# A change to a kernel

A Trainium2 kernel in raw Bass. Each change is traced through the code before it is run; then its result is given, and at the end why.

## The inputs

From the reference program:

~~~python
kernel_name = 'mk_seq_preln_d1_jaxref_r2_58f5d5'
~~~

The reference program's inputs, by name, type and shape:

~~~text
L0_attn_hidden_states: float32 [4, 1024, 1024]
L0_attn_Wq: float32 [1024, 1024]
L0_attn_bq: float32 [1024]
L0_attn_Wk: float32 [1024, 1024]
L0_attn_bk: float32 [1024]
L0_attn_Wv: float32 [1024, 1024]
L0_attn_bv: float32 [1024]
L0_ffn_weight: float32 [1024, 1024]
L0_ffn_scale_weight: float32 [1024]
L0_ffn_bias: float32 [1024]
~~~

## The kernel

This version passes the check below. Parts that the changes do not touch are left out, as marked.

~~~python
from contextlib import ExitStack
import concourse.bass as bass
from concourse import mybir
F32 = mybir.dt.float32
F32R = mybir.dt.float32r
U32 = mybir.dt.uint32
ALU = mybir.AluOpType
ACT = mybir.ActivationFunctionType
AX = mybir.AxisListType
P = 128
BATCH, SEQ, HID, HEADS = 4, 1024, 1024, 16
HD = HID // HEADS
PAIRS = HEADS // 2
KC = HID // P
TILES = SEQ // P
HALF = 512
BLK = 128
STEPS = SEQ // (2 * BLK)
TOPK = 64
EPS = 1e-5
SLICES = 3 * PAIRS
BUFS = SLICES // 2
EVENTS = STEPS + 1
MISC = 4
ROUNDS = BATCH + 1
NEWTON = 3
ROOT_GUESS = 0x5F3759DF
LN_LINKS = 5 + 3 * NEWTON
SKIP = float(1 << 20)
ROWS = BATCH * SEQ * HEADS
TOKENS = BATCH * SEQ
OUT_TILES = TOKENS // P
TOP_STEPS = 3 * (TOPK // 8)
# ... lines 34 to 42 stand in the diff
    out_tiles = out.rearrange("n (t p) c -> (n t) p c", p=P)
    with ExitStack() as ctx:
        def sb(name, shape, dt=F32):
            return ctx.enter_context(nc.sbuf_tensor(name, shape, dt))
# ... lines 47 to 53 stand in the diff
        qT_cur = sb("qT_cur", [P, SEQ])
        q_nat = sb("q_nat", [P, TILES, P])
        q_sq = sb("q_sq", [P, SEQ // 2])
        qT_hi, qT_lo = sb("qT_hi", [P, SEQ], F32R), sb("qT_lo", [P, SEQ], F32R)
        kT_hi, kT_lo = sb("kT_hi", [P, SEQ], F32R), sb("kT_lo", [P, SEQ], F32R)
        vT = sb("vT", [P, SEQ])
# ... lines 60 to 80 stand in the diff
        idx_eq, idx_dup = sb("idx_eq", [HALF_HEADS, 2, TOPK - 2]), sb("idx_dup", [HALF_HEADS, 2])
        idx_row, idx_dst, idx_skip = (sb(name, [HALF_HEADS, TOPK]) for name in ("idx_row", "idx_dst", "idx_skip"))
        idx_out = sb("idx_out", [HALF_HEADS, 2, TOPK], U32)
        row_base, batch_base = sb("row_base", [HALF_HEADS, 2]), sb("batch_base", [P, 1])
# ... lines 85 to 91 left out
        pv_sum = sb("pv_sum", [P, 2, 4, HD])
# ... lines 93 to 100 stand in the diff
        turn = ctx.enter_context(nc.psum_tensor("turn", [P, 1024], F32))
        pv = ctx.enter_context(nc.psum_tensor("pv", [P, 512], F32))
        misc = ctx.enter_context(nc.psum_tensor("misc", [P, 512], F32))
        score4 = score[:, :].rearrange("p (g k) -> p g k", g=4)
        const_in = sem("const_in"); bias_in = sem("bias_in"); ident_zero = sem("ident_zero"); ident_set = sem("ident_set")
        base_set = sem("base_set"); pad_zero = sem("pad_zero"); edge_zero = sem("edge_zero")
        raw_in = [sem(f"raw_in{b}") for b in range(2)]
# ... lines 108 to 117 stand in the diff
        proj_done = [sem(f"proj_done{h}") for h in range(2)]
        proj_free = [sem(f"proj_free{h}") for h in range(2)]
        qT_set = [sem(f"qT_set{h}") for h in range(2)]
        q_turned = [sem(f"q_turned{h}") for h in range(2)]
# ... lines 122 to 125 left out
        top_step = sem("top_step"); idx_set = sem("idx_set"); idx_dma = sem("idx_dma"); idx_cols_in = sem("idx_cols_in")
# ... lines 127 to 129 left out
        scored = sem("scored"); max_set = sem("max_set"); exp_set = sem("exp_set")
# ... lines 131 to 139 left out
        h_set = sem("h_set"); hb_set = sem("hb_set"); lin_done = [sem(f"lin_done{h}") for h in range(2)]
# ... lines 141 to 151 left out
        def tile_tokens(j):
# ... lines 153 to 160 stand in the diff
        proj_banks, turn_banks = [proj[:, h, :] for h in range(2)], [turn[:, h * 512:h * 512 + 512] for h in range(2)]
        passed = sem("passed")
        def apart(eng):
            eng.sem_inc(passed, 1)
        block = ctx.enter_context(nc.Block())
        @block.sync
        def _(sp):
# ... lines 168 to 179 stand in the diff
                sp.wait_ge(w_split[b], count + 1)
                sp.dma_start(w_raw[b][:, :], wstream[i % SLICES]).then_inc(raw_in[b], 16)
            def store_ctx(n, hp, s):
# ... lines 183 to 195 stand in the diff
                    sp.dma_start(w_raw[0][:, :], next_slices[0]).then_inc(raw_in[0], 16)
                store_ctx(n, hp, 0)
                store_ctx(n, hp, 1)
                if next_slices:
                    sp.wait_ge(w_split[1], n * BUFS + PAIRS // 2 + 3 + hp)
                    sp.dma_start(w_raw[1][:, :], next_slices[1]).then_inc(raw_in[1], 16)
                store_ctx(n, hp, 2)
                store_ctx(n, hp, 3)
# ... lines 204 to 212 stand in the diff
                            load_slice(n, i + 4)
# ... lines 214 to 225 stand in the diff
            for i in range(2, 4):
                load_slice(0, i)
            with sp.Fori(0, BATCH - 1) as n:
# ... lines 229 to 235 stand in the diff
                    sp.wait_ge(h_set, 2 * j + b + 1)
                    apart(sp)
# ... lines 238 to 251 left out
        def _(pool):
# ... lines 253 to 282 left out
            def normalise(n, hp, s):
                u = n * PAIRS + hp
                pool.wait_ge(inv_set, u * EVENTS + s + 1)
                pool.wait_ge(pv_free, u * EVENTS + s + 2)
                pool.wait_ge(ctx_stored[s % 2], u * (16 * STEPS // 2) + 16 * (s // 2) + 16)
                pool.tensor_tensor(ctx_out[:, s % 2].rearrange("p b h d -> p h b d"),
                                   pv_sum[:, s % 2].rearrange("p (h b) d -> p h b d", h=2),
                                   row_inv[:, 4 * s:4 * s + 4].rearrange("p (h b) -> p h b", h=2).unsqueeze(3)
                                   .broadcast_to([P, 2, 2, HD]),
                                   ALU.mult).then_inc(ctx_set, 1)
# ... lines 293 to 306 left out
            def gather(n, half):
# ... lines 308 to 311 left out
                apart(pool)
                for hp in range(half * HALF_PAIRS, (half + 1) * HALF_PAIRS):
# ... lines 314 to 327 stand in the diff
                store_rows(n, 0)
# ... lines 329 to 332 left out
                with pool.Fori(0, HALF_PAIRS) as hp:
                    unit(n, hp)
                store_rows(n, 1)
# ... lines 336 to 344 stand in the diff
                for b in range(2):
                    pool.wait_ge(ctx_stored[b], (n + 1) * (16 * PAIRS * STEPS // 2) + 16)
# ... lines 347 to 371 left out
        def _(pe):
# ... lines 373 to 391 left out
            def project_pair(first, count, b, half, part):
# ... lines 393 to 396 left out
                mm = project(b, half, b, part)
# ... lines 398 to 404 stand in the diff
                        pe.wait_ge(xT_set, 2 * (t - 2) + h + 1)
                    for k in range(KC // 2):
# ... lines 407 to 423 stand in the diff
                    last = pe.transpose(turn[:, h * 512 + t * P:h * 512 + t * P + P],
                                        qT_cur[:, h * HALF + t * P:h * HALF + t * P + P], ident[:, :])
                last.then_inc(q_turned[h], 1)
# ... lines 427 to 433 left out
            def turn_early_q(n, hp, h):
                pe.wait_ge(proj_free[hp], n * SLICES + h + 2)
                if hp == 0:
                    pe.wait_ge(pT_set, n * (2 * PAIRS * EVENTS))
                else:
                    pe.wait_ge(q_nat_set[h], n * PAIRS + hp)
# ... lines 440 to 446 stand in the diff
                project_half(n, 2 * j, 1)
# ... lines 448 to 499 left out
            def turn_v(u, g, first):
                if g == 0:
                    pe.wait_ge(proj_free[0], first + 3)
                else:
                    pe.wait_ge(m_set, u * MISC + g)
                apart(pe)
                for j, col in V_GROUPS[g]:
                    a, z = tile_tokens(j)
# ... lines 508 to 514 stand in the diff
                pe.wait_ge(m_set, u * MISC + 4)
                for qs, ks, first, stop in ((gq_hi, kT_hi, True, False), (gq_lo, kT_hi, False, False),
# ... lines 517 to 538 left out
            def attend(n, hp, following=True, last=False):
# ... lines 540 to 552 left out
                scores(u, 1, first)
# ... lines 554 to 564 stand in the diff
                part(3)
# ... lines 566 to 576 left out
            def opening_q(b, half, part):
# ... lines 578 to 589 stand in the diff
                project_q(n, 3)
                for part in range(2):
                    project_pair(n * SLICES + PAIRS, n * BUFS + PAIRS // 2, 1, 0, part)
                project_pair(n * SLICES + PAIRS, n * BUFS + PAIRS // 2, 0, 1, 0)
                turn_norms(n, 1)
# ... lines 595 to 600 stand in the diff
            for t in range(FIRST + 1):
# ... lines 602 to 609 left out
# ... lines 610 to 618 stand in the diff
                    pe.wait_ge(lin_set, t)
                for k in range(KC):
                    mm = pe.transpose(turn[:, k * P:k * P + P], x_norm[:, b, k * P:k * P + P], ident[:, :])
                mm.then_inc(lin_turned, 1)
# ... lines 623 to 644 left out
        def _(act):
# ... lines 646 to 650 left out
            def first_hi(t):
                bank = (score_banks, turn_banks)[t % 2]
                for h in range(2):
# ... lines 654 to 677 stand in the diff
                apart(act)
# ... lines 679 to 685 stand in the diff
                act.wait_ge(q_squared[h], n * PAIRS + hp + 1)
                act.wait_ge(q_stored[h], n * (16 * PAIRS) + hp * 16 + 16)
                act.copy(q_nat[:, 4 * h:4 * h + 4, :].rearrange("p t d -> p (t d)"),
                         turn[:, h * 512:h * 512 + 512]).then_inc(q_nat_set[h], 1)
# ... lines 690 to 710 left out
            def k_hi_out(n, hp, h):
                act.wait_ge(proj_done[1], n * SLICES + PAIRS + 2 * hp + h + 1)
                apart(act)
                act.activation(kT_hi[:, h * HALF:h * HALF + HALF], proj[:, 1, :], ACT.Identity,
                               bias=bk_c[:, bass.ds(hp, 1)]).then_inc(k_hi_set[h], 1)
# ... lines 716 to 754 left out
            def attend(n, hp, following=True, early=False, last=False):
                u = n * PAIRS + hp
                def out(b, h):
                    if last:
                        if following:
                            early_q_out(n + 1, b, h)
                    elif b == 0:
# ... lines 762 to 804 stand in the diff
                for hp in range(2):
                    for h in range(2):
                        q_nat_out(n, hp, h)
                q_pairs_out(n, 1)
# ... lines 809 to 816 stand in the diff
                    attend(n, hp)
                attend(n, PAIRS - 2, early=True)
# ... lines 819 to 825 stand in the diff
            with act.Fori(0, BATCH - 1) as n:
# ... lines 827 to 844 left out
        def _(dve):
# ... lines 846 to 861 left out
            def link_of(steps, links, between=None):
                def link(ins):
                    links[0] += 1
                    ins.then_inc(ln_step, 1)
                    if between is not None:
# ... lines 867 to 878 stand in the diff
                                                                                      ln_sq, ln_less))
                dve.wait_ge(ln_step, steps + 1)
                apart(dve)
                for i in range(at, at + size):
                    last = dve.bn_aggr(ln_mv[:, i, :], ln_stats[:, i, :, :].rearrange("p a b -> p (a b)"))
                link(last)
                dve.tensor_scalar(minus_half, ln_mv[:, at:at + size, 1], EPS, -0.5, ALU.add, ALU.mult)
                link(dve.tensor_scalar(var, ln_mv[:, at:at + size, 1], EPS, None, ALU.add))
                link(dve.tensor_scalar(bits, var.bitcast(U32), 1, None, ALU.logical_shift_right))
                link(dve.tensor_scalar(rstd.bitcast(U32), bits, -1.0, float(ROOT_GUESS), ALU.mult, ALU.add))
                for _ in range(NEWTON):
                    link(dve.tensor_tensor(sq, rstd, rstd, ALU.mult))
# ... lines 891 to 924 stand in the diff
                    dve.wait_ge(xT_hi_set, 2 * t + h + 1)
# ... lines 926 to 938 stand in the diff
                dve.tensor_tensor(q_sq[:, :], src, src, ALU.mult).then_inc(q_squared[h], 1)
                dve.wait_ge(q_squared[h], n * PAIRS + hp + 2)
                dve.tensor_reduce(norms[:, 4 * h:4 * h + 4, bass.ds(2 * hp, 2)],
                                  q_sq[:, :].rearrange("p (t h d) -> p t h d", h=2, d=HD),
# ... lines 943 to 949 stand in the diff
                                         ALU.mult, ALU.subtract).then_inc(q_split, 1)
            def k_lo_out(n, hp, h):
                tok = slice(h * HALF, h * HALF + HALF)
                dve.wait_ge(k_hi_set[h], n * PAIRS + hp + 1)
                dve.scalar_tensor_tensor(kT_lo[:, tok], proj[:, 1, :], bk_c[:, bass.ds(hp, 1)],
                                         kT_hi[:, tok].bitcast(F32), ALU.add, ALU.subtract).then_inc(proj_free[1], 1)
# ... lines 956 to 1048 left out
            def g_out(n, u, hp):
                dve.wait_ge(pv_lo_set, u * EVENTS + EVENTS)
                dve.tensor_tensor(g_sum[0:64, :], pv4[0:64, 0, 0:HD], pv_lo[0:64, 0, :], ALU.add)
                dve.tensor_tensor(g_sum[64:P, :], pv4[64:P, 1, 0:HD], pv_lo[64:P, 0, :], ALU.add).then_inc(pv_free, 1)
# ... lines 1053 to 1122 stand in the diff
            def early_lo(k):
                if k % 3 == 0 and k < 3 * FIRST:
                    first_lo(k // 3 - 1)
            for t in range(FIRST):
# ... lines 1127 to 1133 stand in the diff
            first_normalise(FIRST)
            first_lo(FIRST - 1)
            for t in range(FIRST + 1, TILES):
# ... lines 1137 to 1148 stand in the diff
                        r = 4 * (j - PAIRS // 4) + i
                        for step in range(3 * r, 3 * r + 3):
                            top_find(n, 0, step)
                split_q(n * PAIRS, 0)
                top_rows(n, 0)
                k_lo_out(n, 0, 0)
                top_find(n, 1, 0)
# ... lines 1156 to 1178 stand in the diff
                normalise(lin_h[:, b, :], x_norm[:, b, :], 0, ln_set)
# ... lines 1180 to 1205 left out
def kernel(**inputs):
# ... lines 1207 to 1212 left out
    def columns(v):
        return np.ascontiguousarray(np.asarray(v).reshape(-1, P).T)
# ... lines 1215 to 1225 stand in the diff
    for name, a in arrays.items():
# ... lines 1227 to 1231 left out
~~~

## The check

Each version is built for the chip and then run in the instruction-level simulator with its race detector on. The run must end, and the outputs must be finite and agree with the reference within bounds. A version can fail by a data race, a semaphore race, a deadlock, NaN or inf, wrong values, a read of memory that it has not written, or a refusal by the build. The simulator fills memory that was never written with NaN and refuses most reads of bytes that still belong to an earlier tile.

## Change 1, to the kernel above

~~~diff
--- before.py
+++ after.py
@@ -34,9 +34,10 @@
 TOP_LINKS = TOP_STEPS + 5
 HALF_HEADS = HEADS // 2
 HALF_PAIRS = PAIRS // 2
-def build(nc, rows_in, wstream, bq, bk, bv, scale_ffn, bias_ffn, out):
+def build(nc, rows_in, cols_in, wstream, bq, bk, bv, scale_ffn, bias_ffn, out):
     q_rows = nc.dram_tensor("q_rows", (SEQ * HEADS, HD), F32, kind="Internal").ap()
     ctx_rows = nc.dram_tensor("ctx_rows", (ROWS, HD), F32, kind="Internal").ap()
+    stat_rows = nc.dram_tensor("stat_rows", (BATCH, 2, SEQ), F32, kind="Internal").ap()
     idx_dram = nc.dram_tensor("idx_dram", (BATCH, 2 * HEADS * TOPK), U32, kind="Internal").ap()
     q_tiles = q_rows.rearrange("(t p h) d -> p t (h d)", p=P, h=HEADS)
     ctx_tiles = ctx_rows.rearrange("(t p h) d -> p t (h d)", p=P, h=HEADS)
@@ -47,7 +48,7 @@
         def sem(name):
             return ctx.enter_context(nc.semaphore(name))
         xT_hi, xT_lo = sb("xT_hi", [P, KC, SEQ], F32R), sb("xT_lo", [P, KC, SEQ], F32R)
-        q_store = sb("q_store", [P, TILES + 2, SEQ])
+        q_store = sb("q_store", [P, PAIRS, SEQ])
         w_raw = [sb(f"w_raw{b}", [P, KC * P]) for b in range(2)]
         w_hi = [sb(f"w_hi{b}", [P, KC * P], F32R) for b in range(2)]
         w_lo = [sb(f"w_lo{b}", [P, KC * P], F32R) for b in range(2)]
@@ -60,21 +61,18 @@
         v_nat = sb("v_nat", [P, TILES + 1, 2, P], F32R)
         probs = sb("probs", [P, SEQ])
         pT_hi, pT_lo = sb("pT_hi", [P, SEQ + P], F32R), sb("pT_lo", [P, SEQ + P], F32R)
-        x_norm = sb("x_norm", [P, 2, HID])
+        x_buf, x_norm = sb("x_buf", [P, 2, HID]), sb("x_norm", [P, 2, HID])
         ident = sb("ident", [P, P])
         bq_c, bk_c, bv_c = sb("bq_c", [P, PAIRS]), sb("bk_c", [P, PAIRS]), sb("bv_c", [P, PAIRS])
-        scale_c = sb("scale_c", [P, KC])
         bias_b = sb("bias_b", [P, HID])
         ln_stats, ln_mv = sb("ln_stats", [P, TILES, 2, 6]), sb("ln_mv", [P, TILES, 2])
         ln_var, ln_bits = sb("ln_var", [P, TILES]), sb("ln_bits", [P, TILES], U32)
         ln_rstd, ln_sq, ln_less = (sb(name, [P, TILES]) for name in ("ln_rstd", "ln_sq", "ln_less"))
         ln_minus_half = sb("ln_minus_half", [P, TILES])
-        ln_scale = sb("ln_scale", [P, 1])
-        is_weight, zero_c = sb("is_weight", [P, 1], U32), sb("zero_c", [P, 1])
+        zero_c = sb("zero_c", [P, 1])
         norms = sb("norms", [P, TILES, HEADS])
         norm_rows = x_norm[0:HALF_HEADS, :, :]
-        last_rows, xn_row = q_store[:, 0, :], q_store[:, TILES + 1, :]
-        x_buf = [last_rows, xn_row]
+        mean_b, rstd_b = x_norm[:, 0, :], x_norm[:, 1, :]
         top_val = sb("top_val", [HALF_HEADS, 8])
         top_idx = sb("top_idx", [HALF_HEADS, TOPK], U32)
         idx_f = sb("idx_f", [HALF_HEADS, TOPK])
@@ -93,8 +91,8 @@
         ctx_out = sb("ctx_out", [P, 2, 2, 2, HD])
         g_sum = sb("g_sum", [P, HD])
         g_ctx = sb("g_ctx", [P, PAIRS, HD])
-        lin_c, lin_h = q_store[:, 1:3, :], q_store[:, 3:5, :]
-        lin_hb, lin_o = q_store[:, 5:7, :], q_store[:, 7:9, :]
+        lin_c, lin_h = q_store[:, 0:2, :], q_store[:, 2:4, :]
+        lin_hb, lin_o = q_store[:, 4:6, :], q_store[:, 6:8, :]
         xlT_hi, xlT_lo = [kT_hi, qT_hi], [kT_lo, qT_lo]
         proj = ctx.enter_context(nc.psum_tensor("proj", [P, 2, 512], F32))
         score = ctx.enter_context(nc.psum_tensor("score", [P, 1024], F32))
@@ -108,10 +106,11 @@
         w_hi_set = sem("w_hi_set")
         w_split = [sem(f"w_split{b}") for b in range(2)]
         first_in = [sem(f"first_in{b}") for b in range(4)]
-        rows_loaded = sem("rows_loaded")
-        weight_set = sem("weight_set")
+        rows_loaded = [sem(f"rows_loaded{b}") for b in range(2)]
+        rows_seen = sem("rows_seen"); stat_set = sem("stat_set"); stat_out = sem("stat_out"); stat_in = sem("stat_in")
+        col_in = sem("col_in"); last_col_in = sem("last_col_in"); col_centred = sem("col_centred"); col_scaled = sem("col_scaled")
         ln_step = sem("ln_step"); xn_set = sem("xn_set")
-        x_turned = sem("x_turned"); row_out = sem("row_out")
+        x_turned = sem("x_turned")
         xT_hi_set = sem("xT_hi_set"); xT_set = sem("xT_set")
         lin_in = [sem(f"lin_in{b}") for b in range(2)]
         ln_set = sem("ln_set"); lin_turned = sem("lin_turned"); lin_hi_set = sem("lin_hi_set"); lin_set = sem("lin_set")
@@ -153,8 +152,12 @@
             return max(0, P * j - 64), min(SEQ, P * j + 64)
         V_GROUPS = [[(0, 0), (8, 128), (1, 256), (2, 384)], [(3, 0), (4, 128), (5, 256), (6, 384)], [(7, 0)]]
         V_PIECES = [[(64, 0, TILES, 2, 0), (P, 1, 1, 2, 256)], [(P, 3, 1, 4, 0)], [(P, 7, 1, 1, 0)]]
-        ROW_ORDER = [TILES - 1] + list(range(TILES - 1))
-        EARLY_ROWS, LATE_ROWS = (1, 2, 3, 4), (5, 6, 0)
+        COLS = list(range(KC - 3)) + [KC - 1, KC - 3, KC - 2]
+        SCALE_AT = {(5, 3): (0,), (5, 4): (1, 2), (5, 6): (3, 4), (6, 0): (5,), (6, 1): (6,), (6, 3): (7,)}
+        LO_AT = {(6, 5): (0, 1), (6, 6): (2, 3, 4, 5, 6, 7), (7, 1): (0, 1, 2), (7, 2): (3, 4, 5), (7, 3): (6, 7)}
+        HI_AT = {(6, 4): (0, 1), (6, 5): (2, 3), (6, 6): (4, 5, 6, 7), (7, 0): (0, 1, 2), (7, 1): (3, 4, 5), (7, 2): (6, 7)}
+        def column(k):
+            return x_buf[:, 1, :] if k == KC - 1 else q_store[:, k, :]
         X_COUNT = 2 * TILES
         score_banks = [score[:, h * 512:h * 512 + 512] for h in range(2)]
         FIRST = TILES // 2
@@ -168,12 +171,13 @@
             for b in range(2):
                 sp.sem_inc(q_stored[b], 16)
                 sp.sem_inc(o_stored[b], 16)
+            sp.sem_inc(col_in, 16)
             for t in range(TILES):
                 if t >= 4:
                     sp.wait_ge(first_in[t % 4], 16)
-                sp.dma_start(q_store[:, t + 1, :], rows_in[t]).then_inc(first_in[t % 4], 16)
+                sp.dma_start(q_store[:, t, :], rows_in[t]).then_inc(first_in[t % 4], 16)
                 if t == 1:
-                    for dst, src in ((bq_c, bq), (bk_c, bk), (bv_c, bv), (scale_c, scale_ffn)):
+                    for dst, src in ((bq_c, bq), (bk_c, bk), (bv_c, bv)):
                         sp.dma_start(dst[:, :], src).then_inc(const_in, 16)
             def load_slice(n, i):
                 b, count = i % 2, n * BUFS + i // 2
@@ -183,13 +187,36 @@
                 sp.wait_ge(ctx_set, n * (PAIRS * STEPS) + hp * STEPS + s + 1 + STEPS)
                 sp.dma_start(ctx_tiles[:, bass.ds(n * TILES + 2 * s, 2), bass.ds(hp * P, P)],
                              ctx_out[:, s % 2].rearrange("p b h d -> p b (h d)")).then_inc(ctx_stored[s % 2], 16)
-            def load_rows(n, hp):
-                sp.wait_ge(q_split, n * PAIRS + hp + 1)
+            def load_rows(n, j):
+                for b in range(2):
+                    if not (isinstance(j, int) and j == 0):
+                        sp.wait_ge(rows_seen, n * TILES + 2 * j + b - 1)
+                    apart(sp)
+                    sp.dma_start(x_buf[:, b, :], rows_in[n * TILES + 2 * j + b + TILES]).then_inc(rows_loaded[b], 16)
+            def load_column(n, k):
+                sp.wait_ge(q_split, n * PAIRS + k + 1)
                 apart(sp)
-                sp.wait_ge(rows_loaded, n * (16 * TILES) + 16 * hp + 16)
+                sp.wait_ge(col_in, n * (16 * (KC - 1)) + 16 * k + 16)
                 apart(sp)
-                sp.dma_start(q_store[:, bass.ds(hp + 1, 1), :].rearrange("p a c -> p (a c)"),
-                             rows_in[n * TILES + hp + TILES]).then_inc(rows_loaded, 16)
+                sp.dma_start(q_store[:, bass.ds(k, 1), :].rearrange("p a c -> p (a c)"),
+                             cols_in[n * KC + k + KC]).then_inc(col_in, 16)
+            def load_last_column(n):
+                sp.wait_ge(rows_seen, n * TILES + TILES)
+                apart(sp)
+                sp.dma_start(x_buf[:, 1, :], cols_in[n * KC + 2 * KC - 1]).then_inc(last_col_in, 16)
+            def spread_stats(n):
+                sp.wait_ge(stat_set, n + 1)
+                apart(sp)
+                for i, src in enumerate((ln_mv[:, :, 0], ln_rstd[:, :])):
+                    sp.dma_start(stat_rows[n, i].rearrange("(t p) -> p t", p=P), src,
+                                 allow_slow_non_contiguous=True).then_inc(stat_out, 16)
+                sp.wait_ge(stat_out, n * 32 + 32)
+                apart(sp)
+                for i, dst in enumerate((mean_b, rstd_b)):
+                    sp.dma_start(dst, stat_rows[n, i].partition_broadcast(P)).then_inc(stat_in, 16)
+            def spread_scale(n):
+                sp.wait_ge(top_step, (n + 1) * (2 * TOP_LINKS))
+                sp.dma_start(rstd_b, scale_ffn.partition_broadcast(P)).then_inc(stat_in, 16)
             def stores(n, hp, next_slices):
                 if next_slices:
                     sp.wait_ge(w_split[0], n * BUFS + PAIRS // 2 + 3 + hp)
@@ -204,9 +231,8 @@
             def batch(n, following):
                 sp.wait_ge(xT_set, n * X_COUNT + X_COUNT)
                 apart(sp)
-                sp.wait_ge(rows_loaded, n * (16 * TILES))
-                apart(sp)
-                sp.dma_start(last_rows, rows_in[n * TILES + 2 * TILES - 1]).then_inc(rows_loaded, 16)
+                if following:
+                    load_rows(n, 0)
                 for i in range(PAIRS):
                     for h in range(2):
                         if h == 0:
@@ -214,12 +240,26 @@
                         sp.wait_ge(q_nat_set[h], n * PAIRS + i + 1)
                         sp.dma_start(q_tiles[:, 4 * h:4 * h + 4, i * P:i * P + P],
                                      q_nat[:, 4 * h:4 * h + 4, :]).then_inc(q_stored[h], 16)
-                with sp.Fori(0, PAIRS - 2) as hp:
-                    load_rows(n, hp)
+                apart(sp)
+                with sp.Fori(0, HALF_PAIRS - 1) as hp:
+                    load_column(n, hp)
+                    if following:
+                        load_rows(n, hp + 1)
                     stores(n, hp, [wstream[PAIRS + 4 + 2 * hp], wstream[PAIRS + 5 + 2 * hp]])
-                load_rows(n, PAIRS - 2)
-                stores(n, PAIRS - 2, [wstream[0], wstream[1]] if following else None)
-                stores(n, PAIRS - 1, [wstream[2], wstream[3]] if following else None)
+                for hp in range(HALF_PAIRS - 1, PAIRS):
+                    if hp < KC - 1:
+                        load_column(n, hp)
+                    if hp == HALF_PAIRS:
+                        load_last_column(n)
+                        if not following:
+                            spread_scale(n)
+                    if hp == HALF_PAIRS + 1 and following:
+                        spread_stats(n)
+                    if hp < PAIRS - 2:
+                        stores(n, hp, [wstream[PAIRS + 4 + 2 * hp], wstream[PAIRS + 5 + 2 * hp]])
+                    else:
+                        i = 2 * (hp - PAIRS + 2)
+                        stores(n, hp, [wstream[i], wstream[i + 1]] if following else None)
             for i in range(2):
                 load_slice(0, i)
             sp.dma_start(bias_b[:, :], bias_ffn.partition_broadcast(P)).then_inc(bias_in, 16)
@@ -229,7 +269,7 @@
                 batch(n, True)
             batch(BATCH - 1, False)
             def load_x(t, b):
-                sp.dma_start(x_buf[b], rows_in[t]).then_inc(lin_in[b], 16)
+                sp.dma_start(x_buf[:, b, :], rows_in[t]).then_inc(lin_in[b], 16)
                 sp.dma_start(lin_c[:, b, :], ctx_tiles[:, t, :]).then_inc(lin_in[b], 16)
             def load_pair(j):
                 for b in range(2):
@@ -314,14 +354,27 @@
                     pool.indirect_dma_start(q_sel[:, hp, :], None, q_rows,
                                             bass.IndirectOffsetOnAxis(ap=idx_cols[:, 0, hp:hp + 1], axis=0)
                                             ).then_inc(sel_in[half], 16)
-            def unit(n, hp, key=True, value=True):
+            def centre(n, ks):
+                for k in ks:
+                    i = COLS.index(k)
+                    if i == 0:
+                        pool.wait_ge(stat_in, n * 32 + 32)
+                    if k == KC - 1:
+                        pool.wait_ge(last_col_in, n * 16 + 16)
+                    else:
+                        pool.wait_ge(col_in, n * (16 * (KC - 1)) + 16 * k + 32)
+                    apart(pool)
+                    pool.tensor_tensor(column(k), column(k), mean_b, ALU.subtract).then_inc(col_centred, 1)
+            def unit(n, hp, key=True, value=True, cols=((), (), (), ())):
                 if key:
                     split_key(n, hp)
                 for s in range(STEPS - 1):
                     normalise(n, hp, s)
+                    centre(n, cols[s])
                 if value:
                     split_value(n, hp)
                 normalise(n, hp, STEPS - 1)
+                centre(n, cols[STEPS - 1])
             def batch(n, following):
                 for i in range(4, PAIRS + 2):
                     split_by_half(n, i)
@@ -336,9 +389,9 @@
                 load_columns(n, 1)
                 gather(n, 1)
                 apart(pool)
-                with pool.Fori(HALF_PAIRS, PAIRS - 2) as hp:
-                    unit(n, hp)
-                unit(n, PAIRS - 2, value=following)
+                unit(n, HALF_PAIRS)
+                unit(n, PAIRS - 3, cols=(COLS[0:1], COLS[1:3], COLS[3:5], COLS[5:7]) if following else ((),) * STEPS)
+                unit(n, PAIRS - 2, value=following, cols=(COLS[7:8], (), (), ()) if following else ((),) * STEPS)
                 unit(n, PAIRS - 1, key=following, value=following)
                 if following:
                     split_by_half(n, SLICES + 3)
@@ -398,7 +451,7 @@
                 if part == 1:
                     mm.then_inc(proj_done[b], 1)
             def turn_first(t):
-                src, bank = q_store[:, t + 1, :], (score_banks, turn_banks)[t % 2]
+                src, bank = q_store[:, t, :], (score_banks, turn_banks)[t % 2]
                 pe.wait_ge(xn_set, t + 1)
                 for h in range(2):
                     if t >= 2:
@@ -407,17 +460,6 @@
                         c = h * HALF + k * P
                         mm = pe.transpose(bank[h][:, k * P:k * P + P], src[:, c:c + P], ident[:, :])
                     mm.then_inc(x_turned, 1)
-            def turn_row(n, u, i, h):
-                if h == 0:
-                    pe.wait_ge(xn_set, n * TILES + i + TILES + 1)
-                    pe.wait_ge(m_set, u * MISC + 3)
-                apart(pe)
-                if h == 1:
-                    pe.wait_ge(row_out, 2 * u + 1)
-                for k in range(KC // 2):
-                    c = h * HALF + k * P
-                    mm = pe.transpose(misc[:, k * P:k * P + P], xn_row[:, c:c + P], ident[:, :])
-                mm.then_inc(x_turned, 1)
             def turn_q(n, hp, h):
                 pe.wait_ge(qT_set[h], n * (PAIRS - 2) + hp - 1)
                 for t in range(4):
@@ -440,7 +482,7 @@
                 apart(pe)
                 for t in range(4):
                     c = h * HALF + t * P
-                    last = pe.transpose(turn[:, h * 512 + t * P:h * 512 + t * P + P], q_store[:, hp + 1, c:c + P],
+                    last = pe.transpose(turn[:, h * 512 + t * P:h * 512 + t * P + P], q_store[:, hp, c:c + P],
                                         ident[:, :])
                 last.then_inc(q_turned[h], 1)
             def project_q(n, j, norms_too=False):
@@ -508,7 +550,7 @@
                     mm = pe.transpose(misc[0:z - a, col:col + P], vT[:, a:z], ident[:, :])
                 mm.then_inc(m_turned, 1)
             def turn_gq(u):
-                pe.wait_ge(row_out, 2 * u + 2)
+                pe.wait_ge(m_set, u * MISC + 3)
                 pe.wait_ge(pad_set, u + 1)
                 pe.transpose(misc[:, 0:P], q_pad[:, :], ident[:, :]).then_inc(m_turned, 1)
             def global_scores(u):
@@ -554,11 +596,9 @@
                 part(1)
                 turn_v(u, 2, first)
                 weigh(u, 0)
-                turn_row(n, u, hp, 0)
                 turn_p(u, 1)
                 scores(u, 2, first)
                 part(2)
-                turn_row(n, u, hp, 1)
                 weigh(u, 1)
                 turn_p(u, 2)
                 scores(u, 3, first)
@@ -578,12 +618,13 @@
                 if part == 0 and b == 0:
                     pe.wait_ge(xT_set, (half + 1) * (X_COUNT // 2))
                 project_pair(0, 0, b, half, part)
-            def batch(n, following):
+            def head(n):
                 turn_early_q(n, 0, 0)
                 turn_early_q(n, 0, 1)
                 project_half(n, 2, 0, (0,))
                 turn_early_q(n, 1, 0)
                 project_half(n, 2, 0, (1,))
+            def rest(n, following):
                 turn_early_q(n, 1, 1)
                 project_q(n, 1)
                 project_q(n, 2, norms_too=True)
@@ -595,6 +636,8 @@
                 project_pair(n * SLICES + PAIRS, n * BUFS + PAIRS // 2, 0, 1, 1)
                 for part in range(2):
                     project_pair(n * SLICES + PAIRS, n * BUFS + PAIRS // 2, 1, 1, part)
+                pe.wait_ge(norm_rows_set, n * 2 + 2)
+                apart(pe)
                 with pe.Fori(0, PAIRS - 1) as hp:
                     attend(n, hp)
                 attend(n, PAIRS - 1, following, last=True)
@@ -610,9 +653,11 @@
             for b in range(2):
                 for part in range(2):
                     opening_q(b, 1, part)
+            head(0)
             with pe.Fori(0, BATCH - 1) as n:
-                batch(n, True)
-            batch(BATCH - 1, False)
+                rest(n, True)
+                head(n + 1)
+            rest(BATCH - 1, False)
             def turn_lin(t, b):
                 pe.wait_ge(ln_set, t + 1)
                 if not (isinstance(t, int) and t == 0):
@@ -654,24 +699,17 @@
                     act.wait_ge(x_turned, 2 * t + h + 1)
                     act.copy(xT_hi[:, 4 * h:4 * h + 4, t * P:t * P + P],
                              bank[h].rearrange("p (k t) -> p k t", t=P)).then_inc(xT_hi_set, 1)
-            def keep_row(n, u, i, h):
-                act.wait_ge(x_turned, (n + 1) * X_COUNT + 2 * i + h + 1)
+            def column_hi(n, i, half):
+                k, tok = COLS[i], slice(half * HALF, half * HALF + HALF)
+                act.wait_ge(col_scaled, n * KC + i + 1)
+                if i == 0:
+                    act.wait_ge(proj_done[1], n * SLICES + SLICES - 1 + half)
                 apart(act)
-                act.copy(q_store[:, bass.ds(i, 1), h * 512:h * 512 + 512].rearrange("p a c -> p (a c)"),
-                         misc[:, :]).then_inc(row_out, 1)
-            def row_hi(n, i):
-                t = ROW_ORDER[i]
-                act.wait_ge(proj_done[1], n * SLICES + SLICES - (i in EARLY_ROWS))
-                act.wait_ge(row_out, 2 * (n * PAIRS + i) + 2)
-                apart(act)
-                act.copy(xT_hi[:, :, t * P:t * P + P],
-                         q_store[:, i, :].rearrange("p (k t) -> p k t", t=P)).then_inc(xT_hi_set, 2)
+                act.copy(xT_hi[:, k, tok], column(k)[:, tok]).then_inc(xT_hi_set, 1)
             def early_q_out(n, hp, h):
                 act.wait_ge(proj_done[hp], n * SLICES + h + 1)
-                if not (isinstance(n, int) and n == 0):
-                    act.wait_ge(xT_set, n * X_COUNT + 2 * hp + 2)
                 apart(act)
-                act.activation(q_store[:, hp + 1, h * HALF:h * HALF + HALF], proj[:, hp, :], ACT.Identity,
+                act.activation(q_store[:, hp, h * HALF:h * HALF + HALF], proj[:, hp, :], ACT.Identity,
                                bias=bq_c[:, hp:hp + 1]).then_inc(proj_free[hp], 1)
             def q_out(n, hp, h):
                 act.wait_ge(proj_done[h], n * SLICES + hp + 1)
@@ -679,7 +717,7 @@
                 tok = slice(h * HALF, h * HALF + HALF)
                 act.activation(qT_cur[:, tok], proj[:, h, :], ACT.Identity,
                                bias=bq_c[:, bass.ds(hp, 1)]).then_inc(qT_set[h], 1)
-                act.activation(q_store[:, bass.ds(hp + 1, 1), tok].rearrange("p a t -> p (a t)"), proj[:, h, :], ACT.Identity,
+                act.activation(q_store[:, bass.ds(hp, 1), tok].rearrange("p a t -> p (a t)"), proj[:, h, :], ACT.Identity,
                                bias=bq_c[:, bass.ds(hp, 1)]).then_inc(proj_free[h], 1)
             def q_nat_out(n, hp, h):
                 act.wait_ge(q_turned[h], n * PAIRS + hp + 1)
@@ -762,43 +800,41 @@
                         v_out(n, hp + 1, h)
                     else:
                         k_hi_out(n, hp + 1, h)
-                def rows_hi(i):
-                    if early and i in EARLY_ROWS or last and i in LATE_ROWS:
-                        row_hi(n, i)
+                def columns(place):
+                    if early or last:
+                        for i in HI_AT.get((hp, place), ()):
+                            column_hi(n, i, int(last))
                 v_hi_out(u, 0)
                 exps(u, 0)
-                rows_hi(5)
+                columns(0)
                 v_hi_out(u, 1)
                 p_hi_out(u, 0)
                 exps(u, 1)
                 out(0, 0)
-                rows_hi(6)
+                columns(1)
                 v_hi_out(u, 2)
                 pv_lo_out(u, 0)
-                keep_row(n, u, hp, 0)
                 p_hi_out(u, 1)
                 exps(u, 2)
-                rows_hi(0)
-                keep_row(n, u, hp, 1)
+                columns(2)
                 pv_lo_out(u, 1)
                 p_hi_out(u, 2)
                 exps(u, 3)
                 if last:
-                    row_hi(n, TILES - 1)
                     out(1, 0)
                 pv_lo_out(u, 2)
                 gq_hi_out(u)
                 p_hi_out(u, 3)
-                rows_hi(1)
-                rows_hi(2)
+                columns(4)
+                if not last:
+                    act.wait_ge(scored, u * EVENTS + EVENTS)
+                    out(1, 0)
                 global_exps(u)
                 pv_lo_out(u, 3)
-                if not last:
-                    out(1, 0)
-                rows_hi(3)
+                columns(5)
                 out(0, 1)
                 gp_hi_out(u)
-                rows_hi(4)
+                columns(6)
                 out(1, 1)
                 g_lo_out(u)
             def batch(n, following):
@@ -809,8 +845,8 @@
                 q_pairs_out(n, 2, norms_too=True)
                 q_pairs_out(n, 3)
                 v_out(n, 0, 0)
+                k_hi_out(n, 0, 0)
                 norms_out(n, 1)
-                k_hi_out(n, 0, 0)
                 v_out(n, 0, 1)
                 k_hi_out(n, 0, 1)
                 with act.Fori(0, PAIRS - 2) as hp:
@@ -819,7 +855,7 @@
                 attend(n, PAIRS - 1, following, last=True)
             for t in range(TILES):
                 first_hi(t)
-            act.wait_ge(const_in, 64)
+            act.wait_ge(const_in, 48)
             for h in range(2):
                 for hp in range(2):
                     early_q_out(0, hp, h)
@@ -867,12 +903,14 @@
                         between(links[0])
                     dve.wait_ge(ln_step, steps + links[0])
                 return link
-            def moments(src, i, last=True):
+            def moments(src, i, last=True, seen=None):
                 for half in range(2):
                     stats = dve.bn_stats(ln_stats[:, i, half, :], src[:, half * 512:half * 512 + 512])
-                if last:
+                if seen is not None:
+                    stats.then_inc(seen, 1)
+                elif last:
                     stats.then_inc(ln_step, 1)
-            def roots(steps, size=1, weight_scale=None, at=0, between=None):
+            def roots(steps, size=1, at=0, between=None):
                 links = [1]
                 link = link_of(steps, links, between)
                 var, minus_half, bits, rstd, sq, less = (x[:, at:at + size] for x in (ln_var, ln_minus_half, ln_bits, ln_rstd,
@@ -891,34 +929,33 @@
                     link(dve.tensor_tensor(less, sq, minus_half, ALU.mult))
                     link(dve.scalar_tensor_tensor(rstd, less, 1.5, rstd, ALU.add, ALU.mult))
                 assert links[0] == LN_LINKS
-                if weight_scale is not None:
-                    link(dve.tensor_copy(ln_scale[:, :], weight_scale))
-                    apart(dve)
-                    dve.copy_predicated(ln_mv[:, 0, 0:1], is_weight[:, :], zero_c[:, :])
-                    link(dve.copy_predicated(ln_rstd[:, 0:1], is_weight[:, :], ln_scale[:, :]))
             def normalise(src, dst, i, done):
                 dve.tensor_scalar(dst, src, ln_mv[:, i, 0:1], ln_rstd[:, i:i + 1], ALU.subtract, ALU.mult).then_inc(done, 1)
             FIRST_STEPS = 2 * LN_LINKS
-            ROW_STEPS = BATCH * TILES * (LN_LINKS + 2)
-            def row_moments(n, i, tile):
-                g = n * TILES + i
-                dve.wait_ge(rows_loaded, g * 16 + 16)
-                dve.wait_ge(xn_set, g + TILES)
+            ROW_STEPS = (BATCH - 1) * LN_LINKS
+            def row_moments(n, j):
+                for b in range(2):
+                    dve.wait_ge(rows_loaded[b], n * (8 * TILES) + 16 * j + 16)
+                    apart(dve)
+                    moments(x_buf[:, b, :], 2 * j + b, seen=rows_seen)
+            def row_roots(n):
+                dve.wait_ge(rows_seen, n * TILES + TILES)
                 apart(dve)
-                moments(tile, 0)
-            def row_roots(n, i, scale):
-                roots((n * TILES + i) * (LN_LINKS + 2) + FIRST_STEPS, 1, scale)
-            def row_normalise(n, i, tile):
-                dve.wait_ge(x_turned, (n + 1) * X_COUNT + 2 * i)
+                dve.sem_inc(ln_step, 1)
+                roots(FIRST_STEPS + n * LN_LINKS, TILES)
+                dve.sem_inc(stat_set, 1)
+            def column_scale(n, i, following):
+                k = COLS[i]
+                if following:
+                    dve.wait_ge(col_centred, n * KC + i + 1)
+                else:
+                    dve.wait_ge(stat_in, n * 32 + 16)
+                    if k == KC - 1:
+                        dve.wait_ge(last_col_in, n * 16 + 16)
+                    else:
+                        dve.wait_ge(col_in, n * (16 * (KC - 1)) + 16 * k + 32)
                 apart(dve)
-                normalise(tile, xn_row, 0, xn_set)
-            def last_tile(n):
-                dve.tensor_scalar(is_weight[:, :], batch_base[:, :], float(ROWS - SEQ * HEADS), None, ALU.is_ge
-                                  ).then_inc(weight_set, 1)
-                dve.wait_ge(weight_set, n + 1)
-                row_moments(n, 0, last_rows)
-                row_roots(n, 0, scale_c[:, KC - 1:KC])
-                row_normalise(n, 0, last_rows)
+                dve.tensor_tensor(column(k), column(k), rstd_b, ALU.mult).then_inc(col_scaled, 1)
             def first_lo(t):
                 bank = (score_banks, turn_banks)[t % 2]
                 for h in range(2):
@@ -926,13 +963,12 @@
                     at = (slice(None), slice(4 * h, 4 * h + 4), slice(t * P, t * P + P))
                     dve.tensor_tensor(xT_lo[at], bank[h].rearrange("p (k t) -> p k t", t=P), xT_hi[at].bitcast(F32),
                                       ALU.subtract).then_inc(xT_set, 1)
-            def row_lo(n, i):
-                t, nth = ROW_ORDER[i], (EARLY_ROWS + LATE_ROWS + (TILES - 1,)).index(i)
-                dve.wait_ge(xT_hi_set, (n + 1) * X_COUNT + 2 * nth + 2)
+            def column_lo(n, i, half):
+                k, tok = COLS[i], slice(half * HALF, half * HALF + HALF)
+                dve.wait_ge(xT_hi_set, (n + 1) * X_COUNT + half * KC + i + 1)
                 apart(dve)
-                at = (slice(None), slice(None), slice(t * P, t * P + P))
-                dve.tensor_tensor(xT_lo[at], q_store[:, i, :].rearrange("p (k t) -> p k t", t=P), xT_hi[at].bitcast(F32),
-                                  ALU.subtract).then_inc(xT_set, 2)
+                dve.tensor_tensor(xT_lo[:, k, tok], column(k)[:, tok], xT_hi[:, k, tok].bitcast(F32),
+                                  ALU.subtract).then_inc(xT_set, 1)
             def norm_of(n, hp, h):
                 dve.wait_ge(q_nat_set[h], n * PAIRS + hp + 1)
                 src = q_nat[:, 4 * h:4 * h + 4, :].rearrange("p t d -> p (t d)")
@@ -943,7 +979,7 @@
                                   AX.X, ALU.add).then_inc(norm_set, 1)
                 dve.wait_ge(norm_set, n * (2 * PAIRS) + 2 * hp + h + 1)
             def split_q(u, hp):
-                src = q_store[:, bass.ds(hp + 1, 1), :].rearrange("p a t -> p (a t)")
+                src = q_store[:, bass.ds(hp, 1), :].rearrange("p a t -> p (a t)")
                 dve.tensor_scalar(qT_hi[:, :], src, HD ** -0.5, None, ALU.mult).then_inc(qh_set, 1)
                 dve.wait_ge(qh_set, u + 1)
                 dve.scalar_tensor_tensor(qT_lo[:, :], src, HD ** -0.5, qT_hi[:, :].bitcast(F32),
@@ -1053,70 +1089,71 @@
                 dve.wait_ge(pv_free, u * EVENTS + EVENTS + 1)
                 dve.tensor_scalar(g_ctx[:, bass.ds(hp, 1), :].rearrange("p a d -> p (a d)"), g_sum[:, :],
                                   row_inv[:, 4 * STEPS:4 * STEPS + 1], None, ALU.mult).then_inc(g_set, 1)
-            def attend(n, hp, half, top=(), early=False, last=False):
-                u = n * PAIRS + hp
-                tile = q_store[:, bass.ds(hp + 1, 1), :].rearrange("p a c -> p (a c)")
-                def rows_lo(i):
-                    if early and i in EARLY_ROWS or last and i not in EARLY_ROWS:
-                        row_lo(n, i)
+            def attend(n, hp, half, top=(), following=True):
+                u, last = n * PAIRS + hp, hp == PAIRS - 1
                 def top_norms(k):
                     if k < len(top):
                         top_find(n, 1, top[k])
                         if top[k] == TOP_STEPS - 1:
                             top_rows(n, 1)
+                def columns(place):
+                    for i in SCALE_AT.get((hp, place), ()):
+                        column_scale(n, i, following)
+                    for i in LO_AT.get((hp, place), ()):
+                        column_lo(n, i, int(last))
                 maxima(u, 0)
                 v_lo_out(u, 0)
                 top_norms(0)
-                rows_lo(5)
+                columns(0)
                 v_lo_out(u, 1)
                 p_lo_out(u, 0)
                 maxima(u, 1)
                 inverses(u, 0)
                 top_norms(1)
-                rows_lo(6)
+                columns(1)
                 v_lo_out(u, 2)
                 pv_sums(u, 0)
                 p_lo_out(u, 1)
                 maxima(u, 2)
                 inverses(u, 1)
                 top_norms(2)
-                rows_lo(0)
+                columns(2)
                 pv_sums(u, 1)
                 p_lo_out(u, 2)
                 maxima(u, 3)
                 inverses(u, 2)
                 pad_q(n, u, hp, half)
                 top_norms(3)
-                rows_lo(7)
+                columns(3)
                 pv_sums(u, 2)
                 gq_lo_out(u)
                 p_lo_out(u, 3)
                 inverses(u, 3)
                 top_norms(4)
-                rows_lo(1)
-                rows_lo(2)
+                columns(4)
                 global_maxima(u)
                 if not last:
-                    row_moments(n, hp + 1, tile)
+                    k_lo_out(n, hp + 1, 0)
                 pv_sums(u, 3)
-                top_norms(5)
                 if not last:
                     split_q(u + 1, hp + 1)
-                    k_lo_out(n, hp + 1, 0)
-                rows_lo(3)
+                columns(5)
                 gp_lo_out(u)
                 inverses(u, STEPS)
-                rows_lo(4)
+                top_norms(5)
+                if following and hp < HALF_PAIRS:
+                    row_moments(n, hp)
+                if following and hp == HALF_PAIRS:
+                    row_roots(n)
+                columns(6)
                 if not last:
-                    row_roots(n, hp + 1, scale_c[:, bass.ds(hp, 1)])
-                    row_normalise(n, hp + 1, tile)
                     k_lo_out(n, hp + 1, 1)
                 g_out(n, u, hp)
             def first_moments(t):
                 dve.wait_ge(first_in[t % 4], 16 * (t // 4) + 16)
-                moments(q_store[:, t + 1, :], t, last=(t == FIRST - 1))
+                moments(q_store[:, t, :], t, last=(t == FIRST - 1))
             def first_normalise(t):
-                normalise(q_store[:, t + 1, :], q_store[:, t + 1, :], t, xn_set)
+                normalise(q_store[:, t, :], q_store[:, t, :], t, xn_set)
             def late_moments(k):
                 if k % 3 == 0 and k < 3 * FIRST:
                     first_moments(FIRST + k // 3 - 1)
@@ -1127,7 +1164,7 @@
                 first_moments(t)
             roots(0, FIRST, between=late_moments)
             dve.wait_ge(first_in[3], 32)
-            moments(q_store[:, TILES, :], TILES - 1)
+            moments(q_store[:, TILES - 1, :], TILES - 1)
             for t in range(FIRST):
                 first_normalise(t)
             roots(LN_LINKS, FIRST, at=FIRST, between=early_lo)
@@ -1137,12 +1174,11 @@
                 first_normalise(t)
                 first_lo(t - 1)
             first_lo(TILES - 1)
-            dve.wait_ge(const_in, 64)
-            def batch(n):
+            dve.wait_ge(const_in, 48)
+            def batch(n, following):
                 with dve.Fori(0, PAIRS // 4) as j:
                     for b, h in ((0, 0), (0, 1), (1, 0), (1, 1)):
                         norm_of(n, 2 * j + b, h)
-                last_tile(n)
                 for j in range(PAIRS // 4, PAIRS // 2):
                     for i, (b, h) in enumerate(((0, 0), (0, 1), (1, 0), (1, 1))):
                         norm_of(n, 2 * j + b, h)
@@ -1156,23 +1192,21 @@
                 top_find(n, 1, 1)
                 top_find(n, 1, 2)
                 k_lo_out(n, 0, 1)
-                attend(n, 0, 0, top=range(3, 8))
-                attend(n, 1, 0, top=range(8, 13))
-                attend(n, 2, 0, top=range(13, 18))
-                attend(n, 3, 0, top=range(18, TOP_STEPS))
-                apart(dve)
-                with dve.Fori(HALF_PAIRS, PAIRS - 2) as hp:
-                    attend(n, hp, 1)
-                attend(n, PAIRS - 2, 1, early=True)
-                attend(n, PAIRS - 1, 1, last=True)
-            with dve.Fori(0, BATCH) as n:
-                batch(n)
+                attend(n, 0, 0, range(3, 8), following)
+                attend(n, 1, 0, range(8, 13), following)
+                attend(n, 2, 0, range(13, 18), following)
+                attend(n, 3, 0, range(18, TOP_STEPS), following)
+                for hp in range(HALF_PAIRS, PAIRS):
+                    attend(n, hp, 1, (), following)
+            with dve.Fori(0, BATCH - 1) as n:
+                batch(n, True)
+            batch(BATCH - 1, False)
             def lin_norm(t, b, turn2):
                 dve.wait_ge(lin_in[b], 32 * turn2 + 32)
                 if not (isinstance(t, int) and t < 2):
                     dve.wait_ge(hb_set, t - 1)
                     dve.wait_ge(lin_turned, t - 1)
-                dve.tensor_tensor(lin_h[:, b, :], x_buf[b], lin_c[:, b, :], ALU.add).then_inc(h_set, 1)
+                dve.tensor_tensor(lin_h[:, b, :], x_buf[:, b, :], lin_c[:, b, :], ALU.add).then_inc(h_set, 1)
                 dve.wait_ge(h_set, t + 1)
                 moments(lin_h[:, b, :], 0)
                 roots(FIRST_STEPS + ROW_STEPS + t * LN_LINKS)
@@ -1215,11 +1249,12 @@
     q, k, v = (slices(inputs[f"L0_attn_W{c}"]) for c in "qkv")
     vk = np.stack([v, k], axis=1).reshape(2 * PAIRS, P, KC * P)
     arrays = {
-        "rows": np.concatenate([np.asarray(inputs["L0_attn_hidden_states"]).reshape(-1, HID),
-                                np.asarray(inputs["L0_ffn_weight"])]).reshape(-1, P, HID),
+        "rows": np.asarray(inputs["L0_attn_hidden_states"]).reshape(-1, P, HID),
+        "cols": np.concatenate([np.asarray(inputs["L0_attn_hidden_states"]).transpose(0, 2, 1).reshape(-1, SEQ),
+                                np.asarray(inputs["L0_ffn_weight"]).T]).reshape(-1, P, SEQ),
         "wstream": np.concatenate([q, vk], axis=0),
         "bq": columns(inputs["L0_attn_bq"]), "bk": columns(inputs["L0_attn_bk"]), "bv": columns(inputs["L0_attn_bv"]),
-        "scale_ffn": columns(inputs["L0_ffn_scale_weight"]),
+        "scale_ffn": np.asarray(inputs["L0_ffn_scale_weight"]),
         "bias_ffn": np.asarray(inputs["L0_ffn_bias"]),
     }
     given, args = {}, []
~~~

### Trace

1. Hunks in order.
- Parameters: `cols_in` added; DRAM `stat_rows` [4, 2, 1024] added.
- SBUF: `q_store` goes from 10 to 8 slots; `x_buf` becomes its own [P, 2, HID] tensor; `scale_c`, `ln_scale` and `is_weight` go; `mean_b`/`rstd_b` alias `x_norm`; the `lin_*` views move down one slot.
- Semaphores: `rows_loaded` becomes a pair; new `rows_seen`, `stat_set`, `stat_out`, `stat_in`, `col_in`, `last_col_in`, `col_centred`, `col_scaled`; `row_out` and `weight_set` go.
- Tables `COLS`, `SCALE_AT`, `LO_AT`, `HI_AT`, and `column(k)`.
- Sync: `load_rows` rewritten; `load_column`, `load_last_column`, `spread_stats`, `spread_scale` added; `batch` reordered.
- Pool: `centre` added inside `unit`.
- PE: `turn_row` removed, `turn_gq` waits on `m_set`, `batch` split into `head` and `rest`.
- ACT: `keep_row`/`row_hi` become `column_hi`; `out(1, 0)` moves ahead of `global_exps`.
- DVE: row functions become `row_moments`, `row_roots`, `column_scale`, `column_lo`; the batch loop becomes three trips plus `batch(BATCH - 1, False)`.
- Host: `cols` array, plain `scale_ffn`.

2. Space. `q_store` loses 2 × 4096 = 8192 bytes per partition and `x_buf` adds 2 × 4096 = 8192. `scale_c`, `ln_scale` and `is_weight` are removed. No growth.

3. Bounds. `cols` has 4 × 8 + 8 = 40 tiles. `load_column` reads `n * KC + k + KC`, at most 24 + 6 + 8 = 38. `load_last_column` reads `n * KC + 2 * KC - 1`, 15 at n = 0 and 39 at n = 3. `load_rows` reads at most 2 × 8 + 6 + 1 + 8 = 31 of 32 row tiles, provided it runs only for following batches. All inside.

4. `col_in`. It starts at 16 from `sp.sem_inc(col_in, 16)`. Load k waits for `n * 112 + 16 * k + 16`: 16 at n = 0, k = 0; 64 at k = 3; 112 at k = 6. Each load raises it by 16, so only one is in flight and a partial count cannot satisfy a later wait, the hazard the Trainium skill's DMA page describes for two DMAs on one semaphore. Readers wait for `16 * k + 32`, the value after load k. Seven loads make 112 per batch, agreeing with `16 * (KC - 1)`.

5. Slot reuse of `q_store`. Is slot k still holding Q when column k lands? `sp.wait_ge(q_split, n * PAIRS + k + 1)` lets the load through after `split_q` of pair k has finished its second read. That closes it.

6. The statistics. `row_roots` does `dve.sem_inc(ln_step, 1)` and then 13 linked steps, so 14 = `LN_LINKS`; three following batches give `ROW_STEPS` = 42, which matches `(BATCH - 1) * LN_LINKS`. The final link waits before `dve.sem_inc(stat_set, 1)`, so the DMA reads finished `ln_mv` and `ln_rstd`. `sp.wait_ge(stat_out, n * 32 + 32)` lands both stores before the broadcasts, which is the ordering the Trainium skill's DMA page requires for a DMA that reads what another wrote. `x_norm` as `norm_rows`: `top_rows(n, 1)` runs at hp = 3, ahead of `row_roots` at hp = 4 on DVE, so the rows are no longer needed when `stat_set` rises.

7. Column chain for a following batch. Pool centres column 0 in unit 5 after `stat_in`, whose DMAs sync issues at hp = 5 ahead of `stores`. DVE scales it at (5, 3). Columns 7 and 5 are centred after the last step of unit 5 and scaled at (6, 0) and (6, 1), column 6 in unit 6 step 0 and scaled at (6, 3). `load_column(n, 6)` is issued at sync's hp = 6 and needs `q_split` 7, given in `attend(n, 5)`. Eight `column_lo` per half make 16 = `X_COUNT`. No cycle appears among these lines.

8. Is `early_q_out` unsafe without its old `xT_set` wait? It writes `q_store[0]` or `q_store[1]` for token half h only, while `column_lo` reads the same slots by halves. The projection feeding `proj_done` needs that half of `xT_lo`; the PE wait for it may stand in left-out lines. The printed lines do not settle it further.

9. `rows_seen`, following batches. The only increment is `moments(x_buf[:, b, :], 2 * j + b, seen=rows_seen)` in `row_moments`. DVE calls that under `if following and hp < HALF_PAIRS`, at hp = 0, 1, 2, 3, two each: 8 per batch. `load_rows(n, j)` waits for `2 * j + b - 1`: at j = 1, 1 and 2; at j = 3, 5 and 6. Each is the moment count that frees that buffer. `load_last_column(0)` waits for 8, reached at `attend(0, 3)`. At n = 2 it waits for 24, reached after three batches.

10. `rows_seen`, the last batch. Sync runs `batch(BATCH - 1, False)` with n = 3. The loop contains:
`if hp == HALF_PAIRS:`
`    load_last_column(n)`
`    if not following: spread_scale(n)`
The first call has no `following` guard. Inside, `sp.wait_ge(rows_seen, n * TILES + TILES)` is 3 × 8 + 8 = 32. Does anything raise it from 24 to 32? DVE's last batch is `batch(BATCH - 1, False)`, whose `attend(..., following)` skips `row_moments` on every pair. `first_moments` and `lin_norm` pass no `seen`. Sync's opening increments cover `q_stored`, `o_stored` and `col_in`, not `rows_seen`. The name is new in this diff, so untouched left-out lines cannot raise it. The value stays 24.

11. Consequence. Sync stops at hp = 4 of the last batch. `spread_scale(3)`, the weight's last column, columns 5 and 6 and the stores from pair 4 on are never issued. DVE at (5, 3) runs `column_scale(3, 0, False)` and waits for `stat_in` of 3 × 32 + 16 = 112 while 96 exist. Pool's `normalise` waits for `ctx_stored` counts that only the missing stores would raise. No engine can free sync.

12. Remaining places. `turn_gq` waits `m_set` for u × 4 + 3, consistent with three V groups read out of `misc`. ACT's early `out(1, 0)` waits for `scored` at u × 5 + 5, so `kT_hi` is overwritten after the global scores. `const_in` is 48 for three constant loads. No earlier failure shows here.

13. Forecast. The unguarded wait in step 10 is certain on every schedule and arrives in the fourth batch, after three that balance. The unseen waits of step 8 are only a possibility. The run is expected to hang, with sync waiting for `rows_seen` 32 and the count resting at 24.

Verdict before the run: it deadlocks (chance of passing: 3 in 100).

### Result

The version deadlocked.

~~~text
DeadlockException: Deadlock detected!
simulate(): machine quiescent with 14 timeline(s) still parked — deadlock:
  The program has branches, so an instruction said to be still to come may never run.
  Core 0: SP is stuck at I-758 (EventSemaphore, just before kernel.py:206): rows_seen (Sem118) is 24 and must be >= 32. Everything found on this core that adds to it has run; DVE I-7333 (BNStats, kernel.py:908) is the last in program order.
  Core 0: PL is stuck at I-1721 (TensorTensor, kernel.py:328): ctx_stored0 (Sem179)
~~~

## Trying a fix

Step 10 already found it: I-758 is the unguarded wait in `load_last_column(3)`, for 3 x 8 + 8 = 32, against the 24 = 3 x 8 `rows_seen` increments of the following batches. Step 11 accounts for Pool parked on `ctx_stored0`. The message is cut there.

~~~diff
--- before.py
+++ after.py
@@ -201,6 +201,7 @@
                 sp.dma_start(q_store[:, bass.ds(k, 1), :].rearrange("p a c -> p (a c)"),
                              cols_in[n * KC + k + KC]).then_inc(col_in, 16)
-            def load_last_column(n):
-                sp.wait_ge(rows_seen, n * TILES + TILES)
+            def load_last_column(n, following):
+                if following:
+                    sp.wait_ge(rows_seen, n * TILES + TILES)
                 apart(sp)
                 sp.dma_start(x_buf[:, 1, :], cols_in[n * KC + 2 * KC - 1]).then_inc(last_col_in, 16)
@@ -251,5 +252,5 @@
                         load_column(n, hp)
                     if hp == HALF_PAIRS:
-                        load_last_column(n)
+                        load_last_column(n, following)
                         if not following:
                             spread_scale(n)
~~~

The last batch loads no rows into `x_buf`. Its opening `xT_set` wait for 3 x 16 + 16 = 64 already covers every `column_lo` read of batch 2, so slot 1 is free without `rows_seen`. Following batches keep their wait. `last_col_in` reaches 64 and `stat_in` 112, as DVE expects. The remaining risk is the first run of the last batch's tail, where `x_buf` and `q_store` pass to the closing stage under left-out waits. Chance of passing: 84 in 100.

The patched version passed the check.

The pass confirms that the wait for `rows_seen` 32 was the fault, and the check found no second one behind it in the last batch's tail. The patched version was not run on a chip. The patch cures the fault: only the last batch drops the wait, and its column load relies on the `xT_set` wait for 64. It gives up no part of the change.

## Why change 1 failed

A wait above the total of all increments never ends. The rule comes from the code's counts. A chip would hang too (not run); the Trainium skill's page on debugging hangs names unsatisfiable semaphore waits as a cause.

Before the change, DVE's loop ran all `BATCH` trips alike, and the last batch loaded and measured the weight's rows as the others did their rows. Each count therefore rose in the last batch too.

The trace in hindsight. The forecast was right, by the true cause. Step 10 decided it, and step 9 supplied the count per batch. The numbers of steps 3 to 7, 9 and 10 recount correctly.

Step 11's claim that DVE reaches (5, 3) is probably wrong. If Pool stops in unit 4 at s = 2, `pv_sum[:, 0]` is still unread, and pair 5's `pv_sums(u, 0)`, which stands ahead of `columns(3)`, should have to wait for that read. The body of `pv_sums` is left out, so this is inferred. The message excerpt does not show DVE's stop.

Step 8 rested on left-out lines. The code it doubts stands unchanged in the patched version, which passed, so the check found no race there.

To carry over. When a loop's final trip is peeled with a flag such as `following`, recount each wait that still runs with the flag false. Multiply the increments per trip by the trips that really make them, add any made outside the loop, and compare with the wait's target in that trip. The increments may come from earlier trips, as those for the `xT_set` wait for 64 do; the wait hangs only if all that can still arrive leave the count below the target.
